# A change to a kernel

A Trainium2 kernel in raw Bass. Each change is traced through the code before it is run; then its result is given, and at the end why.

## The inputs

From the reference program:

~~~python
kernel_name = 'mk_dlrm_tower_d1_rec_r8_64a30c'
~~~

The reference program's inputs, by name, type and shape:

~~~text
r_dense_features: float32 [2048, 128]
ids: int32 [2048, 26]
tbl_0: float32 [1000, 128]
tbl_1: float32 [1250, 128]
tbl_2: float32 [1000, 128]
tbl_3: float32 [125000, 128]
tbl_4: float32 [1250, 128]
tbl_5: float32 [12500, 128]
tbl_6: float32 [1000, 128]
tbl_7: float32 [1000, 128]
tbl_8: float32 [12500, 128]
tbl_9: float32 [12500, 128]
tbl_10: float32 [1250, 128]
tbl_11: float32 [1250, 128]
tbl_12: float32 [1000, 128]
tbl_13: float32 [1000, 128]
tbl_14: float32 [12500, 128]
tbl_15: float32 [1250, 128]
tbl_16: float32 [12500, 128]
tbl_17: float32 [12500, 128]
tbl_18: float32 [1000, 128]
tbl_19: float32 [12500, 128]
tbl_20: float32 [1000, 128]
tbl_21: float32 [12500, 128]
tbl_22: float32 [1000, 128]
tbl_23: float32 [1000, 128]
tbl_24: float32 [1000, 128]
tbl_25: float32 [1000, 128]
W_top1: float32 [607, 512]
b_top1: float32 [512]
W_top2: float32 [512, 256]
b_top2: float32 [256]
W_top3: float32 [256, 1]
~~~

## The kernel

This version passes the check below.

~~~python
from contextlib import ExitStack
import numpy as np
import concourse.bass as bass
import concourse.mybir as mybir
ALU = mybir.AluOpType
ACT = mybir.ActivationFunctionType
F32 = mybir.dt.float32
F32R = mybir.dt.float32r
I32 = mybir.dt.int32
P = 128
TABLES = 26
FIELDS = TABLES + 1
COLS = FIELDS - 1
PAIRS = FIELDS * (FIELDS - 1) // 2
CHUNKS = 3
PC = PAIRS // CHUNKS
TILES = 16
UNITS = TILES // 2
UNIT = 2 * P
QUAD = 4
GROUPS = P // QUAD
BATCH = 8
BATCHES = GROUPS // BATCH
PAIR = 2
HALF = P // 2
USED = HALF + PAIR * FIELDS
CHOICE = [25, 24, 23, 22, 20, 18, 13, 12, 7]
PER_UNIT = [9] * 8
NS = len(CHOICE)
SELECTED_ROWS = 1000
CELLS = 8
PADDED_ROWS = P * CELLS
TABLE_OF = [None] + [t for t in range(TABLES) if t not in CHOICE] + CHOICE[::-1]
def gathered(T):
    return TABLES - PER_UNIT[T // 2]
def lots(T):
    return [list(range(f, min(f + 4, gathered(T) + 1))) for f in range(1, gathered(T) + 1, 4)]
FIRST_ROW = [sum(gathered(t) for t in range(T)) for T in range(TILES + 1)]
FIRST_LOT = [sum(len(lots(t)) for t in range(T)) for T in range(TILES + 1)]
LOT_OF_ROW = [FIRST_LOT[T] + n for T in range(TILES) for n, lot in enumerate(lots(T)) for f in lot]
NL = max(len(lots(T)) for T in range(TILES))
FIRST_SPREAD = [sum(PER_UNIT[:u]) for u in range(UNITS + 1)]
SPLIT_FIRST = [1, 3, 5, 7]
SPLIT_ORDER = SPLIT_FIRST + [k for k in range(NS) if k not in SPLIT_FIRST]
GRAM_ROOMS = 3
SLOTS = 8
LOT_AT = {4: [0, 2, 4, 6], 5: [0, 2, 3, 5, 6], 6: [0, 1, 3, 4, 6, 7]}
PART = 4
TABLE_PARTS = CELLS // PART
WINDOW = 2 * SLOTS - 1
ROWS_RING = 40
ET_RING = 4
IDS_RING = 4
PARTS_RING = 3
X_RING = 4
L1, L2 = 4, 2
PIECES = L1 + L2 + 1
SHARED_FROM = 13
def cells_before(u, w):
    return min(PER_UNIT[u] * CELLS, PER_UNIT[u] * CELLS * w // WINDOW)
def parts_by(u, w):
    return min(PER_UNIT[u] * TABLE_PARTS, cells_before(u, w) // PART + PARTS_RING)
def window_of(s, m):
    return (s + 1) // 2, m + SLOTS * ((s + 1) % 2)
def lots_at(s, m):
    return [n for n, at in enumerate(LOT_AT[len(lots(s))]) if at == m] if s < TILES else []
def batches_at(m):
    return {0: (0, 1), 2: (2, 3)}.get(m, ())
PIECE_AT = {}
for _T in range(TILES - 3):
    for _p in range(PIECES):
        PIECE_AT.setdefault((_T + 2, _p + 1), []).append((_T, _p))
for _p, _m in enumerate([1, 1, 2, 2, 3, 3, 4]):
    PIECE_AT.setdefault((TILES - 1, _m), []).append((TILES - 3, _p))
for _p in range(PIECES):
    PIECE_AT.setdefault((TILES, SLOTS - 1), []).append((TILES - 2, _p))
def run_width(f):
    return COLS if f == 0 else COLS // 2
def pair_loads():
    loads, at = [], 0
    for f in range(FIELDS - 1):
        width, c, row = run_width(f), at // PC, at % PC
        assert row + width <= PC
        if loads and loads[-1][2:4] == [width, c]:
            loads[-1][1] += 1
        else:
            loads.append([f, 1, width, c, row])
        at += width
    assert at == PAIRS
    return loads
LOADS = pair_loads()
def pair_order():
    field = [0] + [1 + t for t in TABLE_OF[1:]]
    order = []
    for f in range(FIELDS - 1):
        for cell in range(f * FIELDS, f * FIELDS + run_width(f)):
            a, b = sorted((field[cell // COLS], field[cell % COLS + 1]))
            order.append(a * (2 * FIELDS - a - 1) // 2 + b - a - 1)
    return order
def reference_order():
    assert sorted(pair_order()) == list(range(PAIRS))
    return pair_order()
def dlrm_tower(nc, xT_in, ids_rows, ids_cols, tables, W_top1, b_top1, W_top2, b_top2, W_top3, out):
    N1, N2 = W_top1.shape[1], W_top2.shape[1]
    assert N1 == L1 * P and N2 == L2 * P and W_top1.shape[0] == 2 * P + PAIRS
    assert all(tables[t].shape[0] == PADDED_ROWS for t in CHOICE)
    out_v = out.rearrange("(p t) o -> p (t o)", p=P)
    gram_dram = nc.dram_tensor("gram_dram", [TILES, FIELDS * COLS, P], F32, kind="Internal").ap()
    with ExitStack() as ctx:
        def sb(name, shape, dt=F32):
            return ctx.enter_context(nc.sbuf_tensor(name, shape, dt))
        def pb(name, shape):
            return ctx.enter_context(nc.psum_tensor(name, shape, F32))
        def sem(name):
            return ctx.enter_context(nc.semaphore(name))
        ids = sb("ids", [P, TILES, TABLES], I32)
        ids_spread = sb("ids_spread", [P, IDS_RING, UNIT], I32)
        row_int = sb("row_int", [P, CELLS], I32)
        row_of = sb("row_of", [P, CELLS])
        ident = sb("ident", [P, P])
        table_hi = sb("table_hi", [P, NS, CELLS, P], F32R)
        table_lo = sb("table_lo", [P, NS, CELLS, P], F32R)
        rows = sb("rows", [P, ROWS_RING, P])
        onehot = sb("onehot", [P, PARTS_RING, PART, UNIT], F32R)
        eT = sb("eT", [P, ET_RING, GROUPS, QUAD, FIELDS])
        gram = sb("gram", [P, 2, PAIR, COLS, GROUPS])
        xT = sb("xT", [P, X_RING, UNIT])
        pairs = sb("pairs", [P, 2, CHUNKS, UNIT])
        w1d = sb("w1d", [P, N1])
        w1p = sb("w1p", [P, CHUNKS, N1])
        w2 = sb("w2", [P, L1, N2])
        w3 = sb("w3", [P, L2])
        b1 = sb("b1", [P, L1])
        b2 = sb("b2", [P, L2])
        h1T = sb("h1T", [P, L1, UNIT])
        h2T = sb("h2T", [P, L2, UNIT])
        y_all = sb("y_all", [P, TILES])
        rooms = [flat[:, k * CELLS * P:(k + 1) * CELLS * P] for flat, count in (
                     (gram[:, :, :, :, :].rearrange("p b i g q -> p (b i g q)"), GRAM_ROOMS),
                     (eT[:, 2:4, :, :, :].rearrange("p t q i f -> p (t q i f)"), 6)) for k in range(count)]
        raws = [rooms[SPLIT_ORDER.index(k)] for k in range(NS)]
        w1x = h1T[:, :, :].rearrange("p c s -> p (c s)").rearrange("p (h n) -> p h n", h=2)
        turned = [pb(f"turned{i}", [P, 4, P]) for i in range(2)]
        product = [pb(f"product{i}", [P, 512]) for i in range(2)]
        layer_ps = [pb(f"layer_ps{i}", [P, 512]) for i in range(2)]
        chosen_ps = [pb(f"chosen_ps{i}", [P, 512]) for i in range(2)]
        ids_in = sem("ids_in")
        spread_in = [sem(f"spread_in{i}") for i in range(IDS_RING)]
        raw_in = [sem(f"raw_in{k}") for k in range(NS)]
        x_in = [sem(f"x_in{i}") for i in range(X_RING)]
        w_in = sem("w_in")
        ident_clear = sem("ident_clear")
        ident_ready = sem("ident_ready")
        row_int_ready = sem("row_int_ready")
        row_of_ready = sem("row_of_ready")
        table_hi_ready = sem("table_hi_ready")
        table_lo_ready = sem("table_lo_ready")
        w1d_ready = sem("w1d_ready")
        landed = [[sem(f"landed{i}_{n}") for n in range(NL)] for i in range(3)]
        lots_turned = sem("lots_turned")
        lots_out = sem("lots_out")
        parts_made = sem("parts_made")
        parts_used = sem("parts_used")
        chosen_out = sem("chosen_out")
        dense_filled = sem("dense_filled")
        products_ready = sem("products_ready")
        products_out = [sem("products_out_dve"), sem("products_out_act")]
        gram_stored = [sem(f"gram_stored{i}") for i in range(2)]
        pairs_in = [sem(f"pairs_in{i}") for i in range(4)]
        layer_ready = sem("layer_ready")
        layer_out = sem("layer_out")
        out_done = sem("out_done")
        WEIGHTS = 7
        def copier(T, m):
            return 0 if T >= SHARED_FROM and m % 2 else 1
        def copied(who, T, m):
            last = T * BATCHES + m
            return sum(copier(n // BATCHES, n % BATCHES) == who for n in range(last + 1))
        def stored(T):
            return 16 * QUAD * (T // 2 + 1)
        block = ctx.enter_context(nc.Block())
        @block.sync
        def _(sp):
            def load_spread(u, k):
                i = FIRST_SPREAD[u] + k
                if i >= IDS_RING:
                    sp.wait_ge(parts_made, TABLE_PARTS * (i - IDS_RING + 1))
                sp.dma_start(ids_spread[:, i % IDS_RING, :],
                             ids_rows[k:k + 1, u * UNIT:(u + 1) * UNIT].partition_broadcast(P))\
                  .then_inc(spread_in[i % IDS_RING], 16)
            def load_table(k):
                sp.dma_start(raws[k], tables[CHOICE[k]].rearrange("(p c) d -> p (c d)", p=P))\
                  .then_inc(raw_in[k], 16)
            def load_x(u):
                if u >= X_RING:
                    sp.wait_ge(layer_ready, PIECES * (2 * (u - X_RING) + 1) + L1)
                sp.dma_start(xT[:, u % X_RING, :], xT_in[:, u * UNIT:(u + 1) * UNIT])\
                  .then_inc(x_in[u % X_RING], 16)
            def store(T):
                for who in range(2):
                    if copied(who, T, BATCHES - 1):
                        sp.wait_ge(products_out[who], copied(who, T, BATCHES - 1))
                cells = gram_dram[T].rearrange("(f g) (i q) -> i f g q", g=COLS, i=QUAD)
                for i in range(QUAD if T < TILES - 1 else QUAD // 2):
                    at = HALF * (i // PAIR) + FIELDS * (i % PAIR)
                    sp.dma_start(cells[i], gram[at:at + FIELDS, T % 2, i % PAIR, :, :])\
                      .then_inc(gram_stored[T % 2], 16)
            def bring_back(T):
                u = T // 2
                if T >= 4:
                    sp.wait_ge(layer_ready, PIECES * (T - 4) + L1)
                sp.wait_ge(gram_stored[T % 2], stored(T))
                for f0, fields, width, c, row in LOADS if T < TILES - 1 else LOADS[0::2]:
                    sp.dma_start(pairs[row:row + fields * width, u % 2, c, (T % 2) * P:(T % 2 + 1) * P],
                                 gram_dram[T][f0 * FIELDS:f0 * FIELDS + max(width, fields * FIELDS), :]
                                 .rearrange("(f w) s -> f w s", f=fields)[:, 0:width])\
                      .then_inc(pairs_in[T % 4], 16)
            sp.dma_start(ids[:, :, :], ids_cols).then_inc(ids_in, 16)
            load_spread(0, 0)
            load_table(0)
            load_spread(0, 1)
            load_table(1)
            load_spread(0, 2)
            load_spread(0, 3)
            load_table(2)
            load_x(0)
            for k in range(3, NS):
                load_table(k)
                if k + 1 < PER_UNIT[0]:
                    load_spread(0, k + 1)
            load_x(1)
            for k in range(3):
                load_spread(1, k)
            sp.dma_start(w1x[:, 0, :], W_top1[0:P, :]).then_inc(w_in, 16)
            sp.dma_start(w1x[:, 1, :], W_top1[P + PAIRS:2 * P + PAIRS, :]).then_inc(w_in, 16)
            sp.dma_start(w1p[0:PC, :, :], W_top1[P:P + PAIRS, :].rearrange("(c p) n -> p c n", p=PC))\
              .then_inc(w_in, 16)
            sp.dma_start(w2[:, :, :], W_top2.rearrange("(c p) n -> p c n", p=P)).then_inc(w_in, 16)
            sp.dma_start(w3[:, :], W_top3.rearrange("(c p) o -> p (c o)", p=P),
                         allow_slow_non_contiguous=True).then_inc(w_in, 16)
            sp.dma_start(b1[:, :], b_top1.rearrange("(c p) -> p c", p=P),
                         allow_slow_non_contiguous=True).then_inc(w_in, 16)
            sp.dma_start(b2[:, :], b_top2.rearrange("(c p) -> p c", p=P),
                         allow_slow_non_contiguous=True).then_inc(w_in, 16)
            load_x(2)
            load_x(3)
            for s in range(1, TILES + 1):
                if s % 2 == 1 and X_RING <= (s + 3) // 2 < UNITS:
                    load_x((s + 3) // 2)
                u, half = (s + 1) // 2, s % 2 == 0
                ahead = [] if u >= UNITS else [(u, k) for k in range(3, PER_UNIT[u])] if not half else \
                    [(u + 1, k) for k in range(3)] if u + 1 < UNITS else []
                cut = 2 if half else 3
                for u, k in ahead[:cut]:
                    load_spread(u, k)
                store(s - 1)
                if not half:
                    for u, k in ahead[cut:-1]:
                        load_spread(u, k)
                bring_back(s - 1)
                for u, k in ahead[cut:] if half else ahead[cut:][-1:]:
                    load_spread(u, k)
            sp.wait_ge(layer_out, PIECES * TILES)
            sp.dma_start(out_v, y_all[:, :]).then_inc(out_done, 16)
            sp.wait_ge(out_done, 16)
        @block.gpsimd
        def _(pool):
            nc.gpsimd.iota(row_int[:, :], pattern=[[1, CELLS]], base=0, channel_multiplier=CELLS)\
              .then_inc(row_int_ready, 1)
            nc.gpsimd.memset(ident[:, :], 0.0).then_inc(ident_clear, 1)
            pool.wait_ge(ident_clear, 1)
            nc.gpsimd.affine_select(out=ident[:, :], in_=ident[:, :], compare_op=ALU.not_equal, fill=1.0,
                                    base=0, pattern=[[-1, P]], channel_multiplier=1).then_inc(ident_ready, 1)
            pool.wait_ge(ids_in, 16)
            for T in range(TILES):
                for n, lot in enumerate(lots(T)):
                    for f in lot:
                        at = FIRST_ROW[T] + f - 1
                        if at >= ROWS_RING:
                            pool.wait_ge(lots_turned, LOT_OF_ROW[at - ROWS_RING] + 1)
                        nc.gpsimd.indirect_dma_start(
                            out=rows[:, at % ROWS_RING, :], out_offset=None, in_=tables[TABLE_OF[f]],
                            in_offset=bass.IndirectOffsetOnAxis(
                                ap=ids[:, T, TABLE_OF[f]:TABLE_OF[f] + 1], axis=0),
                        ).then_inc(landed[T % 3][n], 16)
        @block.vector
        def _(dve):
            dve.wait_ge(row_int_ready, 1)
            nc.vector.tensor_copy(row_of[:, :], row_int[:, :]).then_inc(row_of_ready, 1)
            dve.wait_ge(row_of_ready, 1)
            def make_part(u, h):
                i, at = FIRST_SPREAD[u] + h // TABLE_PARTS, FIRST_SPREAD[u] * TABLE_PARTS + h
                if h % TABLE_PARTS == 0:
                    dve.wait_ge(spread_in[i % IDS_RING], 16 * (i // IDS_RING + 1))
                if at >= PARTS_RING:
                    dve.wait_ge(parts_used, at - PARTS_RING + 1)
                for j in range(PART):
                    c = PART * (h % TABLE_PARTS) + j
                    made = nc.vector.tensor_scalar(onehot[:, at % PARTS_RING, j, :], ids_spread[:, i % IDS_RING, :],
                                                   row_of[:, c:c + 1], None, ALU.is_equal)
                made.then_inc(parts_made, 1)
            def lower_part(k):
                dve.wait_ge(table_hi_ready, SPLIT_ORDER.index(k) + 1)
                nc.vector.tensor_tensor(table_lo[:, k, :, :].rearrange("p c d -> p (c d)"),
                                        raws[k][:, :],
                                        table_hi[:, k, :, :].rearrange("p c d -> p (c d)").bitcast(F32),
                                        ALU.subtract).then_inc(table_lo_ready, 1)
            def copy_products(T, m):
                at = T * BATCHES + m
                if m < 2 and T >= 2:
                    dve.wait_ge(gram_stored[T % 2], stored(T - 2))
                dve.wait_ge(products_ready, at + 1)
                nc.vector.tensor_copy(
                    gram[0:USED, T % 2, :, :, m * BATCH:(m + 1) * BATCH].rearrange("p i g k -> p k (i g)"),
                    product[m % 2][0:USED, 0:BATCH * PAIR * COLS].rearrange("p (k c) -> p k c", k=BATCH))\
                  .then_inc(products_out[0], 1)
            def layer(job, p):
                first = job % 2 * P
                bank = layer_ps[(PIECES * job + p) % 2]
                if job == 0 and p == 0:
                    dve.wait_ge(w1d_ready, 1)
                dve.wait_ge(layer_ready, PIECES * job + p + 1)
                if p < L1:
                    nc.vector.tensor_scalar(h1T[:, p, first:first + P], bank[:, 0:P], b1[:, p:p + 1], 0.0,
                                            ALU.add, ALU.max).then_inc(layer_out, 1)
                elif p < L1 + L2:
                    nc.vector.tensor_scalar(h2T[:, p - L1, first:first + P], bank[:, 0:P], b2[:, p - L1:p - L1 + 1],
                                            0.0, ALU.add, ALU.max).then_inc(layer_out, 1)
                else:
                    nc.vector.tensor_copy(y_all[:, job:job + 1], bank[:, 0:1]).then_inc(layer_out, 1)
            for k in range(NS):
                make_part(0, 2 * k)
                if k in SPLIT_FIRST:
                    lower_part(k)
                make_part(0, 2 * k + 1)
            for n, k in enumerate(SPLIT_ORDER[len(SPLIT_FIRST):]):
                lower_part(k)
                if n < PARTS_RING:
                    make_part(1, n)
            for s in range(1, TILES + 1):
                if s == 2:
                    dve.wait_ge(w_in, 16 * WEIGHTS)
                    nc.vector.tensor_tensor(w1d[:, :], w1x[:, 0, :], w1x[:, 1, :], ALU.add).then_inc(w1d_ready, 1)
                for m in range(SLOTS):
                    for n in batches_at(m):
                        if copier(s - 1, n) == 0:
                            copy_products(s - 1, n)
                    u, w = window_of(s, m)
                    if u < UNITS and 0 < w < WINDOW:
                        for h in range(parts_by(u, w - 1), parts_by(u, w)):
                            make_part(u, h)
                    if u + 1 < UNITS and w == WINDOW:
                        for h in range(PARTS_RING):
                            make_part(u + 1, h)
                    for job, p in PIECE_AT.get((s, m), []):
                        layer(job, p)
            for p in range(PIECES):
                layer(TILES - 1, p)
        @block.scalar
        def _(act):
            def upper_part(k):
                act.wait_ge(raw_in[k], 16)
                nc.scalar.copy(table_hi[:, k, :, :].rearrange("p c d -> p (c d)"), raws[k][:, :])\
                  .then_inc(table_hi_ready, 1)
            def free(T):
                if T >= ET_RING:
                    act.wait_ge(products_ready, BATCHES * (T - ET_RING + 1))
            def copy_lot(T, n):
                L, f0, k = FIRST_LOT[T] + n, lots(T)[n][0], len(lots(T)[n])
                if n == 0:
                    free(T)
                act.wait_ge(lots_turned, L + 1)
                nc.scalar.copy(eT[:, T % ET_RING, :, :, f0:f0 + k].rearrange("p q i f -> p i q f"),
                               turned[L % 2][:, 0:k, :].rearrange("p f (i q) -> p i q f", i=QUAD))\
                  .then_inc(lots_out, 1)
            def copy_chosen(u, k):
                i, t = FIRST_SPREAD[u] + k, 2 * u % ET_RING
                if k == 0:
                    free(2 * u + 1)
                    if u == 1:
                        act.wait_ge(table_lo_ready, NS)
                act.wait_ge(parts_used, TABLE_PARTS * (i + 1))
                nc.scalar.copy(eT[:, t:t + 2, :, :, FIELDS - 1 - k].rearrange("p t q i -> p t i q"),
                               chosen_ps[i % 2][:, 0:UNIT].rearrange("p (t i q) -> p t i q", t=2, i=QUAD))\
                  .then_inc(chosen_out, 1)
            def copy_dense(u):
                t = 2 * u % ET_RING
                act.wait_ge(x_in[u % X_RING], 16 * (u // X_RING + 1))
                free(2 * u + 1)
                nc.scalar.copy(eT[:, t:t + 2, :, :, 0].rearrange("p t q i -> p t i q"),
                               xT[:, u % X_RING, :].rearrange("p (t i q) -> p t i q", t=2, i=QUAD))\
                  .then_inc(dense_filled, 1)
            def copy_products(T, m):
                at = T * BATCHES + m
                if T == 0 and m == 0:
                    act.wait_ge(table_lo_ready, GRAM_ROOMS)
                if m < 2 and T >= 2:
                    act.wait_ge(gram_stored[T % 2], stored(T - 2))
                act.wait_ge(products_ready, at + 1)
                nc.scalar.copy(
                    gram[0:USED, T % 2, :, :, m * BATCH:(m + 1) * BATCH].rearrange("p i g k -> p k (i g)"),
                    product[m % 2][0:USED, 0:BATCH * PAIR * COLS].rearrange("p (k c) -> p k c", k=BATCH))\
                  .then_inc(products_out[1], 1)
            def finish_products():
                T = TILES - 1
                act.wait_ge(products_out[0], copied(0, T, BATCHES - 1))
                act.wait_ge(products_out[1], copied(1, T, BATCHES - 1))
                cells = gram_dram[T].rearrange("(f g) (i q) -> i f g q", g=COLS, i=QUAD)
                for i in range(QUAD // 2, QUAD):
                    at = HALF * (i // PAIR) + FIELDS * (i % PAIR)
                    act.dma_start(cells[i], gram[at:at + FIELDS, T % 2, i % PAIR, :, :])\
                       .then_inc(gram_stored[T % 2], 16)
                act.wait_ge(layer_ready, PIECES * (T - 4) + L1)
                act.wait_ge(gram_stored[T % 2], stored(T))
                for f0, fields, width, c, row in LOADS[1::2]:
                    act.dma_start(pairs[row:row + fields * width, T // 2 % 2, c, T % 2 * P:(T % 2 + 1) * P],
                                  gram_dram[T][f0 * FIELDS:f0 * FIELDS + max(width, fields * FIELDS), :]
                                  .rearrange("(f w) s -> f w s", f=fields)[:, 0:width])\
                       .then_inc(pairs_in[T % 4], 16)
            upper_part(1)
            for k in range(NS):
                copy_chosen(0, k)
                if k in EARLY_LOTS:
                    copy_lot(0, EARLY_LOTS[k])
                for n in {0: [3], 2: [5], 4: [7], 6: [0], 7: [2], 8: [4, 6, 8]}.get(k, []):
                    upper_part(n)
            copy_dense(0)
            for s in range(1, TILES + 1):
                for m in range(SLOTS):
                    for n in batches_at(m):
                        if copier(s - 1, n) == 1:
                            copy_products(s - 1, n)
                    for n in lots_at(s, m):
                        copy_lot(s, n)
                    u, w = window_of(s, m)
                    if u < UNITS and w < WINDOW:
                        for k in range(cells_before(u, w) // CELLS, cells_before(u, w + 1) // CELLS):
                            copy_chosen(u, k)
                    if s % 2 == 1 and m == 1 and u < UNITS:
                        copy_dense(u)
            finish_products()
        @block.tensor
        def _(pe):
            def select(u, cells):
                for q in cells:
                    k, c = divmod(q, CELLS)
                    i = FIRST_SPREAD[u] + k
                    at = FIRST_SPREAD[u] * TABLE_PARTS + q // PART
                    whole = u == 0 and k not in SPLIT_FIRST
                    if c == 0:
                        if whole:
                            pe.wait_ge(raw_in[k], 16)
                        elif u <= 1:
                            pe.wait_ge(table_hi_ready, SPLIT_ORDER.index(k) + 1)
                            pe.wait_ge(table_lo_ready, SPLIT_ORDER.index(k) + 1)
                        if i >= 2:
                            pe.wait_ge(chosen_out, i - 1)
                    if q % PART == 0:
                        pe.wait_ge(parts_made, at + 1)
                    hot = onehot[:, at % PARTS_RING, q % PART, :]
                    if whole:
                        last = nc.tensor.matmul(chosen_ps[i % 2][:, 0:UNIT], raws[k][:, c * P:(c + 1) * P],
                                                hot.bitcast(F32), start=(c == 0), stop=(c == CELLS - 1))
                    else:
                        nc.tensor.matmul(chosen_ps[i % 2][:, 0:UNIT], table_hi[:, k, c, :], hot,
                                         start=(c == 0), stop=False)
                        last = nc.tensor.matmul(chosen_ps[i % 2][:, 0:UNIT], table_lo[:, k, c, :], hot,
                                                start=False, stop=(c == CELLS - 1))
                    if q % PART == PART - 1:
                        last.then_inc(parts_used, 1)
            def transpose_lot(T, n):
                L, lot = FIRST_LOT[T] + n, lots(T)[n]
                pe.wait_ge(landed[T % 3][n], 16 * sum(len(lots(t)[n]) for t in range(T % 3, T + 1, 3) if n < len(lots(t))))
                if L >= 2:
                    pe.wait_ge(lots_out, L - 1)
                for k, f in enumerate(lot):
                    last = nc.tensor.transpose(turned[L % 2][:, k, :], rows[:, (FIRST_ROW[T] + f - 1) % ROWS_RING, :],
                                               ident[:, :])
                last.then_inc(lots_turned, 1)
            def multiply(T, m):
                at = T * BATCHES + m
                if m == 0:
                    pe.wait_ge(lots_out, FIRST_LOT[T + 1])
                    pe.wait_ge(chosen_out, FIRST_SPREAD[T // 2 + 1])
                    pe.wait_ge(dense_filled, T // 2 + 1)
                if at >= 2:
                    who = copier((at - 2) // BATCHES, (at - 2) % BATCHES)
                    pe.wait_ge(products_out[who], copied(who, (at - 2) // BATCHES, (at - 2) % BATCHES))
                for k in range(BATCH):
                    q = m * BATCH + k
                    for half in range(QUAD // PAIR):
                        first = half * PAIR
                        last = nc.tensor.matmul(product[m % 2][half * HALF:half * HALF + PAIR * FIELDS,
                                                               k * PAIR * COLS:(k + 1) * PAIR * COLS],
                                                eT[:, T % ET_RING, q, first:first + PAIR, :].rearrange("p i f -> p (i f)"),
                                                eT[:, T % ET_RING, q, first:first + PAIR, 1:FIELDS],
                                                start=True, stop=True, tile_position=(0, half * HALF))
                last.then_inc(products_ready, 1)
            def layer(job, p):
                u, first = job // 2, job % 2 * P
                j = PIECES * job + p
                bank = layer_ps[j % 2]
                if j >= 2:
                    pe.wait_ge(layer_out, j - 1)
                if p < L1:
                    if j == 0:
                        pe.wait_ge(w_in, 16 * WEIGHTS)
                        pe.wait_ge(w1d_ready, 1)
                    nc.tensor.matmul(bank[:, 0:P], w1d[:, p * P:(p + 1) * P],
                                     xT[:, u % X_RING, first:first + P], start=True, stop=False)
                    if p == 0:
                        pe.wait_ge(pairs_in[job % 4], 16 * len(LOADS) * (job // 4 + 1))
                    for c in range(CHUNKS):
                        last = nc.tensor.matmul(bank[:, 0:P], w1p[0:PC, c, p * P:(p + 1) * P],
                                                pairs[0:PC, u % 2, c, first:first + P],
                                                start=False, stop=(c == CHUNKS - 1))
                elif p < L1 + L2:
                    pe.wait_ge(layer_out, PIECES * job + L1)
                    for c in range(L1):
                        last = nc.tensor.matmul(bank[:, 0:P], w2[:, c, (p - L1) * P:(p - L1 + 1) * P],
                                                h1T[:, c, first:first + P], start=(c == 0), stop=(c == L1 - 1))
                else:
                    pe.wait_ge(layer_out, PIECES * job + L1 + L2)
                    for c in range(L2):
                        last = nc.tensor.matmul(bank[:, 0:1], h2T[:, c, first:first + P], w3[:, c:c + 1],
                                                start=(c == 0), stop=(c == L2 - 1))
                last.then_inc(layer_ready, 1)
            pe.wait_ge(ident_ready, 1)
            for bank in product:
                for k in range(4):
                    nc.tensor.transpose(bank[:, k * P:(k + 1) * P], ident[:, :], ident[:, :])
            for k in range(PER_UNIT[0]):
                select(0, range(k * CELLS, (k + 1) * CELLS))
                if k in EARLY_LOTS:
                    transpose_lot(0, EARLY_LOTS[k])
            for s in range(1, TILES + 1):
                for m in range(SLOTS):
                    for n in batches_at(m):
                        multiply(s - 1, n)
                    for n in lots_at(s, m):
                        transpose_lot(s, n)
                    u, w = window_of(s, m)
                    if u < UNITS and w < WINDOW:
                        select(u, range(cells_before(u, w), cells_before(u, w + 1)))
                    for job, p in PIECE_AT.get((s, m), []):
                        layer(job, p)
            for p in range(PIECES):
                layer(TILES - 1, p)
    return nc
EARLY_LOTS = {1: 0, 3: 1, 4: 2, 6: 3, 7: 4}
def kernel(**inputs):
    import concourse.bacc as bacc
    from concourse.bass_utils import run_bass_kernel_spmd
    nc = bacc.Bacc("TRN2", target_bir_lowering=False, num_devices=1)
    by_tile = lambda a: np.ascontiguousarray(
        a.reshape(P, TILES, a.shape[1]).transpose(2, 1, 0).reshape(a.shape[1], P * TILES))
    W = inputs["W_top1"]
    order = np.concatenate([np.arange(P), P + np.array(reference_order()), np.arange(P + PAIRS, W.shape[0])])
    ids = np.ascontiguousarray(inputs["ids"])
    named = {"xT": by_tile(np.asarray(inputs["r_dense_features"])), "ids_rows": by_tile(ids)[CHOICE],
             "ids_cols": ids.reshape(P, TILES, TABLES), "W_top1": np.ascontiguousarray(np.asarray(W)[order])}
    for name in [f"tbl_{t}" for t in range(TABLES)] + ["b_top1", "W_top2", "b_top2", "W_top3"]:
        named[name] = np.ascontiguousarray(inputs[name])
    for t in CHOICE:
        assert named[f"tbl_{t}"].shape[0] == SELECTED_ROWS
        named[f"tbl_{t}"] = np.pad(named[f"tbl_{t}"], ((0, PADDED_ROWS - SELECTED_ROWS), (0, 0)))
    arrays = {f"in_{name}": a for name, a in named.items()}
    aps = {name: nc.dram_tensor(f"in_{name}", a.shape, mybir.dt.from_np(a.dtype), kind="ExternalInput").ap()
           for name, a in named.items()}
    out = nc.dram_tensor("out_y", [ids.shape[0], 1], F32, kind="ExternalOutput").ap()
    dlrm_tower(nc, aps["xT"], aps["ids_rows"], aps["ids_cols"], [aps[f"tbl_{t}"] for t in range(TABLES)],
               aps["W_top1"], aps["b_top1"], aps["W_top2"], aps["b_top2"], aps["W_top3"], out)
    return run_bass_kernel_spmd(nc, [arrays], core_ids=[0]).results[0]["out_y"]
~~~

## The check

Each version is built for the chip and then run in the instruction-level simulator with its race detector on. The run must end, and the outputs must be finite and agree with the reference within bounds. A version can fail by a data race, a semaphore race, a deadlock, NaN or inf, wrong values, a read of memory that it has not written, or a refusal by the build. The simulator fills memory that was never written with NaN and refuses most reads of bytes that still belong to an earlier tile. The race detector takes semaphore waits and drains, with what follows from them, as order. Queue order serves between TensorE's matmuls and transposes, except in the row-tile case below; on another engine it does not order a compute instruction's write after an earlier compute instruction's read, whatever the distance. It also counts as data races, when nothing orders them, two engines on one PSUM bank and 32-partition quadrant, reads included; two matmuls from different row tiles of one tiling mode into one bank and quadrant; and two Pool instructions in which different Q7 cores both read or both write the same 16 partitions, the cores being counted from each operand's start partition. A wait on an engine's compute instruction covers its earlier compute instructions. Most reads of SBUF or PSUM bytes last written under another tensor's name are refused, padding included.

## Change 1, to the kernel above

~~~diff
--- before.py
+++ after.py
@@ -55,6 +55,7 @@
 X_RING = 4
 L1, L2 = 4, 2
 PIECES = L1 + L2 + 1
+WARM_TURNS = 4
 SHARED_FROM = 13
 def cells_before(u, w):
     return min(PER_UNIT[u] * CELLS, PER_UNIT[u] * CELLS * w // WINDOW)
@@ -171,6 +172,8 @@
         layer_out = sem("layer_out")
         out_done = sem("out_done")
         WEIGHTS = 7
+        def bank_of(job, p):
+            return chosen_ps[p] if job == TILES - 1 and p < 2 else layer_ps[(PIECES * job + p) % 2]
         def copier(T, m):
             return 0 if T >= SHARED_FROM and m % 2 else 1
         def copied(who, T, m):
@@ -316,7 +319,7 @@
                   .then_inc(products_out[0], 1)
             def layer(job, p):
                 first = job % 2 * P
-                bank = layer_ps[(PIECES * job + p) % 2]
+                bank = bank_of(job, p)
                 if job == 0 and p == 0:
                     dve.wait_ge(w1d_ready, 1)
                 dve.wait_ge(layer_ready, PIECES * job + p + 1)
@@ -496,18 +499,27 @@
                                                 eT[:, T % ET_RING, q, first:first + PAIR, 1:FIELDS],
                                                 start=True, stop=True, tile_position=(0, half * HALF))
                 last.then_inc(products_ready, 1)
+            def dense_part(job, p):
+                nc.tensor.matmul(bank_of(job, p)[:, 0:P], w1d[:, p * P:(p + 1) * P],
+                                 xT[:, job // 2 % X_RING, job % 2 * P:job % 2 * P + P],
+                                 start=True, stop=False)
+            def keep_warm(n):
+                for who in range(2):
+                    pe.wait_ge(products_out[who], copied(who, TILES - 1, BATCHES - 1))
+                for _ in range(n):
+                    nc.tensor.matmul(product[0][:, 0:N2], ident[:, :], w2[:, 0, :], start=True, stop=True)
             def layer(job, p):
                 u, first = job // 2, job % 2 * P
                 j = PIECES * job + p
-                bank = layer_ps[j % 2]
-                if j >= 2:
+                bank, ahead = bank_of(job, p), job == TILES - 1 and p < L1
+                if j >= 2 and not ahead:
                     pe.wait_ge(layer_out, j - 1)
                 if p < L1:
                     if j == 0:
                         pe.wait_ge(w_in, 16 * WEIGHTS)
                         pe.wait_ge(w1d_ready, 1)
-                    nc.tensor.matmul(bank[:, 0:P], w1d[:, p * P:(p + 1) * P],
-                                     xT[:, u % X_RING, first:first + P], start=True, stop=False)
+                    if not ahead:
+                        dense_part(job, p)
                     if p == 0:
                         pe.wait_ge(pairs_in[job % 4], 16 * len(LOADS) * (job // 4 + 1))
                     for c in range(CHUNKS):
@@ -544,6 +556,13 @@
                         select(u, range(cells_before(u, w), cells_before(u, w + 1)))
                     for job, p in PIECE_AT.get((s, m), []):
                         layer(job, p)
+                    if s == TILES - 1 and m == 4:
+                        for p in range(2):
+                            dense_part(TILES - 1, p)
+            for p in range(2, L1):
+                pe.wait_ge(layer_out, PIECES * (TILES - 1) + p - 3)
+                dense_part(TILES - 1, p)
+            keep_warm(WARM_TURNS)
             for p in range(PIECES):
                 layer(TILES - 1, p)
     return nc
~~~

### Trace

1. Hunks in diff order.
 - `WARM_TURNS = 4` is a new constant.
 - `bank_of(job, p)` gives `chosen_ps[p]` for job 15 with p 0 or 1, and `layer_ps[(7*job+p) % 2]` otherwise.
 - The DVE `layer` takes its bank from `bank_of`.
 - New PE helper `dense_part` writes columns 0:128 of that bank from `w1d` and `xT`. New PE helper `keep_warm` waits on both `products_out` semaphores and writes `product[0][:, 0:256]` from `ident` and `w2`.
 - PE `layer` sets `ahead` for job 15, p 0..3, which drops the `layer_out` wait and the inline dense matmul.
 - The PE loop issues two dense parts at s=15, m=4. After the loop come two more behind `layer_out` waits, then `keep_warm(4)`, then the seven pieces of job 15.

2. Bank table for job 15, where j = 105+p. p=0 uses chosen_ps[0], p=1 chosen_ps[1], p=2 (j=107) layer_ps[1], p=3 (108) layer_ps[0], p=4 (109) layer_ps[1], p=5 (110) layer_ps[0], p=6 (111) layer_ps[1]. The DVE and PE call the same function, so writer and reader agree. For jobs 0..14 the parity expression is the old one.

3. Is `chosen_ps` still in use at s=15, m=4? `window_of(15, m)` gives u=8, so no select runs there. For u=7, select runs at s=13 (w 0..7) and s=14 (w 8..14). `cells_before(7, 15)` is 72, so cell 71 is issued at s=14, m=6. All PE writes of selections therefore precede in the PE's program order, and matmuls start and complete in that order.

4. Have the ACT reads of `chosen_ps` finished by then? `multiply(14, 0)` runs at s=15, m=0 and executes `pe.wait_ge(chosen_out, FIRST_SPREAD[T // 2 + 1])`. With T//2+1 = 8 that is 72, the total of all `copy_chosen` increments (8 units of 9). The PE passed this wait before m=4, so writing chosen_ps[0] and [1] follows the last ACT read of each. That wait closes the conflict, bank-level included.

5. Operands of the early dense parts: `xT[:, 15//2 % 4 = 3, 128:256]`. Slot 3 holds units 3 and 7. The PE's `dense_filled` wait in `multiply(14, 0)` is for 8, reached after `copy_dense(7)`. That copy first waits `x_in[3]` for 16*(7//4+1) = 32, so unit 7 has landed in full. No `load_x(8)` exists. `w1d` was awaited at j=0 and has no later writer.

6. Does anything disturb the open groups in chosen_ps[0] and [1] between s=15, m=4 and the tail? A `first_mm` matmul clears bits over its own 2 KiB bank and quadrants only. The intervening PE work writes `turned` (tile 15's lots fall at s=15), `product` and `layer_ps`; each tensor is 2 KiB per partition, one bank apiece, eight in total. Nothing starts a group in chosen_ps, so the later `start=False` matmuls find the bits set over columns 0:128 and add. Sum intact.

7. p=2 and p=3 after the loop. `pe.wait_ge(layer_out, PIECES * (TILES - 1) + p - 3)` gives 104 for p=2 and 105 for p=3. The last user of layer_ps[1] is j=103 (job 14, p=5), drained when `layer_out` is 104. The last user of layer_ps[0] is j=104 (job 14, p=6), drained at 105. j=105 and 106 no longer touch these banks. Both counts are exact.

8. Can those waits be met? The PE issues all seven pieces of job 14 at s=16, m=7, as `PIECE_AT` places them there. Within them its waits reach at most 103, j=104's j-1 and also 98+6=104 for p=6 (`PIECES * job + L1 + L2`): that is the drain of j=103, produced by the DVE from `layer_ready` 104. The DVE runs the same pieces at the same slot, then produces 105 on its own. No cycle.

9. Dropped waits. Formerly j=105..108 waited for `layer_out` 104..107. These protected banks only: the L1 matmuls read `w1p`, `pairs`, `w1d` and `xT`, none written by the DVE at that time. `h1T` is written by the DVE only after `layer_ready` is 106 or more, which covers the PE reads by job 13 of the same half. PE reads of `h1T` at p=4 still wait for 109.

10. Bank reuse after p=3. p=4 writes layer_ps[1] after `layer_out` >= 108, the drain of j=107. p=5 writes layer_ps[0] after 109, the drain of j=108. p=6 waits 110 and then 111. Each is sufficient. SP's final target of 112 is still reached, since every piece keeps one increment on each side.

11. DVE reads of chosen_ps. For p=0 it waits `layer_ready` >= 106, carried by the last chunk matmul of the piece; earlier PE instructions, the dense part included, are covered. The ACT reads of that bank ended before the PE passed 72, so the DVE read is ordered behind them too. The bytes at 0:128 were freshly written under the name chosen_ps. b1 indexing is unchanged.

12. `keep_warm`: could product[0] still be read? Tile 15's copies: odd batches go to the DVE, even to ACT. `copied(0, 15, 3)` = 6 (tiles 13..15, two each) and `copied(1, 15, 3)` = 64-6 = 58. These are the full counts, so all reads of product are over. The producing copies depend on `multiply(15, 0..3)` at s=16, m=0 and 2, already issued, and on `gram_stored` of tile 13, which SP supplies from work unrelated to the tail. No deadlock.

13. Legality of the warm matmul: stationary `ident` [128,128] fp32, moving `w2[:, 0, :]` [128,256] fp32, output 256 fp32 = 1024 bytes, within one bank. `ident` is awaited at the start of the tensor block, `w2` through `w_in` at 112. `N2` is local to `dlrm_tower` and asserted as 256. Earlier writes there came from column tiles at row 0 with K=128, so no differing row tile is involved. Nobody reads the result.

14. Tail dependency on pairs: `pairs_in[3]` for job 15 comes from SP and ACT `finish_products`, which need `products_out` and `layer_ready` 81. Neither waits on `keep_warm` or the new dense parts. The p=0 wait still precedes the first read of `pairs`.

15. Python scope: `bank_of` is defined after `chosen_ps` and `layer_ps`; loops reusing `p` sit after the piece loop of their slot. `job % 2 * P:job % 2 * P + P` parses as 128:256.

16. Weighing: no fault was found. The riskiest new access is the PE write into chosen_ps at s=15, m=4, closed by `chosen_out` >= 72 in `multiply(14, 0)`. Next is the layer_ps reuse, closed by 104 and 105. The forecast is that the version will pass.

Verdict before the run: it passes the check (chance of passing: 95 in 100).

### Result

The version passed the check.

## Why change 1 passed

A near version failed with a data race:

~~~text
PsumBankConflict: PSUM bank conflict (core 0): DVE READ(chosen_ps0) and the earlier PE WRITE(chosen_ps0) both use PSUM bank 6, partitions 0-31, and nothing orders them: the earlier instruction is PE instruction #2792 and engine DVE is only synchronized with PE instructions through #2791.
Prior Instruction I-6483 :  PE Matmult out=[dt.float32@chosen_ps0_set+128:[[512, 128], [1, 128]]] in=[dt.float32@pairs_set+768:[[1536, 117], [1, 128]], dt.float32@w1p_set+128:[[1536, 117], [1, 128]]] start_tensor_calc=False stop_tensor_calc=False tile_size=(128, 128) tile_position=(0, 0) 
[cut]
~~~

From that version to this one (the hunks that bear on the fault; 5 others are left out):

~~~diff
--- before.py
+++ after.py
@@ -174,6 +173,6 @@
         out_done = sem("out_done")
         WEIGHTS = 7
-        def own_layer_ps(job, p):
-            return chosen_ps[job - OWN_FROM][:, p * P:(p + 1) * P]
+        def bank_of(job, p):
+            return chosen_ps[p] if job == TILES - 1 and p < 2 else layer_ps[(PIECES * job + p) % 2]
         def copier(T, m):
             return 0 if T >= SHARED_FROM and m % 2 else 1
@@ -321,5 +320,5 @@
             def layer(job, p):
                 first = job % 2 * P
-                bank = own_layer_ps(job, p) if job >= OWN_FROM and p < L1 else layer_ps[(PIECES * job + p) % 2]
+                bank = bank_of(job, p)
                 if job == 0 and p == 0:
                     dve.wait_ge(w1d_ready, 1)
@@ -513,6 +512,6 @@
                 u, first = job // 2, job % 2 * P
                 j = PIECES * job + p
-                bank = own_layer_ps(job, p) if job >= OWN_FROM and p < L1 else layer_ps[j % 2]
-                if j >= 2 and (job < OWN_FROM or p >= L1):
+                bank, ahead = bank_of(job, p), job == TILES - 1 and p < L1
+                if j >= 2 and not ahead:
                     pe.wait_ge(layer_out, j - 1)
                 if p < L1:
~~~

The risk is a bank shared between the piece DVE drains and the piece PE writes next. `ahead` drops the `layer_out` wait for job 15, p 0 to 3, so separation must come from `bank_of`. It gives chosen_ps[0], chosen_ps[1], layer_ps[1] and layer_ps[0], one bank per open piece. Reuse of layer_ps by the early dense parts is held by `pe.wait_ge(layer_out, PIECES * (TILES - 1) + p - 3)`, that is 104 and 105. The earlier ACT reads of chosen_ps are closed by `chosen_out` at 72.

The near version used `chosen_ps[job - OWN_FROM][:, p * P:(p + 1) * P]`, four pieces of a job in one bank, also without the wait. Its message shows the PE write at `chosen_ps0_set+128` from `pairs_set+768` and `w1p_set+128`: job 14, p=1, chunk 0. DVE was synchronized only through #2791 and the write is #2792. The DVE side is likely the drain of p=0, whose offset is not printed. The columns are disjoint, but the message objects to one bank and partitions 0-31. The PSUM page of the Trainium skill states the same bank and quadrant rule for the chip, and says a collision can return wrong data. In this version job 14 again uses alternating layer_ps banks with its `layer_out` wait.

The trace in hindsight. The forecast was right. Steps 2, 4, 7 and 10 decided it together: distinct banks for job 15, finished readers of chosen_ps, and the waits 104, 105 and 108 upward. Step 11 covers the DVE read against earlier PE writes; that the following PE piece lands in another bank rests on step 2's table. Step 8 is false where it says the waits "reach at most 103": p=6 of job 14 waits for 7*14+6 = 104, as the same sentence then adds. The absence of a cycle still holds, since DVE's drain of j=103 gives 104. The pass settles, for the simulator, the doubts over the dropped waits, the long-open groups in chosen_ps and the warm matmuls.

To carry over. When a per-piece drain wait is removed so TensorE can run ahead, check that each piece it may write while VectorE drains another lies in a different PSUM bank; disjoint columns of one bank do not suffice.
